# A change to a kernel

A Trainium2 kernel in raw Bass. Each change is traced through the code before it is run; then its result is given, and at the end why.

## The inputs

From the reference program:

~~~python
kernel_name = 'mk_recurrent_d2_jaxref_r4_c12e85'
~~~

The reference program's inputs, by name, type and shape:

~~~text
L0_attn_x: float32 [8, 512, 256]
L0_attn_Wq: float32 [256, 256]
L0_attn_Wk: float32 [256, 256]
L0_attn_Wv: float32 [256, 256]
L0_attn_norm_w: float32 [8, 32]
L0_attn_Wo: float32 [256, 256]
L0_attn_bo: float32 [256]
L0_attn_diff_weight: float32 []
L0_ffn_w_route: float32 [8, 256]
L0_ffn_compress: float32 [16, 256]
L0_ffn_routed: float32 [8, 256, 16]
L1_attn_W_in: float32 [3072, 256]
L1_attn_b_in: float32 [3072]
L1_attn_k_dist_emb: float32 [11, 64]
L1_attn_v_dist_emb: float32 [11, 64]
L1_attn_W_out: float32 [256, 1024]
L1_attn_b_out: float32 [256]
L1_ffn_theta: float32 [256, 256]
L1_ffn_phi: float32 [256, 256]
L1_ffn_theta_noise: float32 [256, 256]
L1_ffn_phi_noise: float32 [256, 256]
~~~

## The kernel

This version passes the check below. Parts that the changes do not touch are left out, as marked.

~~~python
from contextlib import ExitStack
import numpy as np
import concourse.bass as bass
from concourse import mybir
F32 = mybir.dt.float32
F32R = mybir.dt.float32r
I32 = mybir.dt.int32
ALU = mybir.AluOpType
ACT = mybir.ActivationFunctionType
X = mybir.AxisListType.X
P = 128
B, S, E = 8, 512, 256
KC = E // P
QT = S // P
# ... lines 15 to 38 left out
TOK = NS * B
TT = TOK // P
BLK = 32
NBLK = TOK // BLK
NEG = -1e30
class Semaphores:
    pass
def wait(eng, sem, value):
    if not (isinstance(value, int) and value <= 0):
        eng.wait_ge(sem, value)
def stand_alone(eng, passed):
    eng.sem_inc(passed, 1)
def over_batches(eng, body, before=1):
    for b in range(before):
        body(b)
    with eng.Fori(before, B - 1) as b:
        body(b)
    body(B - 1)
# ... lines 57 to 71 stand in the diff
    if prv:
        jobs += [((2, 3), "OT", b - 1, 0), ((2, 5), "OT", b - 1, 1), ((2, 7), "ZT", b - 1, 0)]
    jobs += [((2, 9), "M", 4 * b + 3, 0)]
    if prv:
        jobs += [((2, 11), "WF", b - 1, 0), ((2, 14), "WF", b - 1, 1)]
# ... lines 77 to 85 stand in the diff
              ("V", 0, 0), ("V", 0, 1), ("V", 0, 2), ("V", 0, 3), ("M", 0, 0)]
LAST_JOBS = [("TD", B - 1, 0)] + [("TA", B - 1, t) for t in range(QT)] + [("OT", B - 1, 0), ("OT", B - 1, 1),
             ("ZT", B - 1, 0)] + [("WF", B - 1, t) for t in range(QT)]
def layer0(nc, io, x1_dram):
    with ExitStack() as ctx:
        def sb(name, shape, dt=F32):
            return ctx.enter_context(nc.sbuf_tensor(name, shape, dt))
        def bank(name):
            return ctx.enter_context(nc.psum_tensor(name, [P, 512], F32))
        def sem(name):
            return ctx.enter_context(nc.semaphore(name))
        ident = sb("ident0", [P, P])
        wqk_h, wqk_l = sb("wqk_h", [P, KC, HALF, P], F32R), sb("wqk_l", [P, KC, HALF, P], F32R)
        wcat = sb("wcat", [P, KC, WCAT])
        wo = sb("wo", [P, KC, E])
        normw = sb("normw", [P, KC])
# ... lines 102 to 112 left out
        xt = sb("xt", [P, KC, S])
        xt_h, xt_l = sb("xt_h", [P, KC, S], F32R), sb("xt_l", [P, KC, S], F32R)
# ... lines 115 to 138 left out
        xr, x1o = sb("xr", [P, QT, E]), sb("x1o", [P, 2, E])
        s_bank = [bank("s_bank0"), bank("s_bank1"), bank("s_bank2")]
        t_bank = [bank("t_bank0"), bank("t_bank1")]
        a_bank = bank("a_bank0")
        d_bank = bank("d_bank")
        misc = bank("misc0")
        park = nc.dram_tensor("park", [2, P, S], F32).ap()
        m = Semaphores()
        m.w_load = sem("w_load0")
        m.wsplit = sem("wsplit0")
        m.x_load = sem("x_load0")
        m.stats = sem("stats0")
        m.aggr = sem("aggr0")
        m.veps_ok = sem("veps_ok0")
        m.rstd_ok = sem("rstd_ok0")
        m.xn_ok = sem("xn_ok0")
# ... lines 155 to 160 stand in the diff
        m.parked = sem("parked0")
        m.stacked = sem("stacked0")
        m.v_psum = sem("v_psum0")
        m.vnew_ok = sem("vnew_ok0")
        m.v_ok = sem("v_ok0")
        m.lc_ok = sem("lc_ok0")
        m.s_done = sem("s_done0")
        m.max_done = sem("max_done0")
        m.m_high = sem("m_high0")
        m.m_low = sem("m_low0")
        m.m_psum = sem("m_psum0")
        m.m_evac = sem("m_evac0")
        m.m_placed = sem("m_placed0")
        m.t_done = sem("t_done0")
        m.exp_done = sem("exp_done0")
        m.sum_ok = sem("sum_ok0")
# ... lines 177 to 199 left out
        m.z_ok = sem("z_ok0")
        m.zt_psum = sem("zt_psum0")
# ... lines 202 to 215 left out
        def drained(kind, i, k):
            return {"XT": (m.xt_low, KC * i + k + 1), "PROJ": (m.qk_low, i + 1), "V": (m.vnew_ok, QT * i + k + 1),
                    "M": (m.m_evac, i + 1), "TD": (m.recip_ok, i + 1), "TA": (m.an_ok, QT * i + k + 1),
                    "OT": (m.ot_evac, KC * i + k + 1), "ZT": (m.zt_evac, i + 1),
                    "WF": (m.wf_gate, QT * i + k + 1)}[kind]
# ... lines 221 to 223 left out
        def _(sp):
# ... lines 225 to 241 left out
            def fill_stacks(i, slot):
                sp.wait_ge(m.parked, 32 * i + 32)
                for r in range(4):
                    for side, stack, part in ((0, qst, r // 2), (1, kst, r % 2)):
                        src = park[part, 64 * side:64 * side + 64, :].rearrange("(h f) q -> f h q", f=F0)
# ... lines 247 to 260 left out
            def store_x1(b, t):
                sp.wait_ge(m.x1_ok, QT * b + t + 1)
                stand_alone(sp, m.sp_passed)
                sp.dma_start(x1_dram[t * P:(t + 1) * P, b, :], x1o[:, t % 2, :]).then_inc(m.x1_stored[t % 2], 16)
            for i in range(3):
                park_parts(i)
                fill_stacks(i, i)
            place_max(0, 0)
            def body(b):
                for hf, v_, kind, i, k in slots(b):
                    if kind == "START" and hf == 0:
                        if not (isinstance(b, int) and b >= B - 1):
                            load_x(b + 1)
                        if not (isinstance(b, int) and b < 1):
                            load_residual(b - 1)
                    if kind == "PROJ":
                        park_parts(i)
# ... lines 278 to 285 stand in the diff
                    if kind == "PROJ":
                        k = (3, 0, 1, 2)[hf]
                    if kind == "M":
                        k = (1, 2, 3, 0)[hf]
                    out.append((hf, v_, kind, i, k))
                return out
            over_batches(sp, body, 2)
            load_residual(B - 1)
            for t in range(QT):
                store_x1(B - 1, t)
            for stored in m.x1_stored:
                sp.wait_ge(stored, 16 * B * QT // 2)
        @block.tensor
        def _(pe):
            pe.wait_ge(m.wsplit, 2)
            pe.wait_ge(m.zeros, 2 * HALF)
            pe.wait_ge(m.which_ok, HALF)
            pe.wait_ge(m.fold, 5)
            def job(kind, i, k):
                if kind == "XT":
                    pe.wait_ge(m.xn_ok, QT * (i + 1))
                    for t in range(QT):
                        mm = pe.transpose(misc[:, t * P:(t + 1) * P], xn[:, t, k * P:(k + 1) * P], ident[:, :])
                    mm.then_inc(m.xt_psum, 1)
                if kind == "PROJ":
                    hf = k
                    n = 0
                    for kc in range(KC):
                        for w, x in ((wqk_h, xt_h), (wqk_h, xt_l), (wqk_l, xt_h)):
                            mm = pe.matmul(misc[:, :], w[:, kc, hf, :], x[:, kc, :], start=(n == 0), stop=(n == 5))
# ... lines 316 to 321 stand in the diff
                    mm.then_inc(m.v_psum, 1)
                if kind == "M":
                    pe.wait_ge(m.m_low, i + 1)
                    for c in range(QT):
                        mm = pe.matmul(misc[MROW:MROW + MROWS, c * P:(c + 1) * P],
                                       msplit[:, c, :, :].bitcast(F32).rearrange("p a h -> p (a h)"),
                                       ident[:, :], start=True, stop=True)
                    mm.then_inc(m.m_psum, 1)
                if kind == "TD":
                    pe.wait_ge(m.d_evac, i + 1)
                    for t in range(QT):
                        mm = pe.transpose(misc[:, t * P:(t + 1) * P], dt_[:, t * P:(t + 1) * P], ident[:, :])
                    mm.then_inc(m.td_psum, 1)
                if kind == "TA":
                    pe.wait_ge(m.a_evac, HALF * (i + 1))
                    for hf in range(HALF):
                        mm = pe.transpose(misc[:, hf * P:(hf + 1) * P], at[:, hf, k * P:(k + 1) * P], ident[:, :])
                    mm.then_inc(m.ta_psum, 1)
                if kind == "OT":
                    pe.wait_ge(m.o_ok, QT * (i + 1))
                    for t in range(QT):
                        mm = pe.transpose(misc[:, t * P:(t + 1) * P], o[:, t, k * P:(k + 1) * P], ident[:, :])
                    mm.then_inc(m.ot_psum, 1)
                if kind == "ZT":
                    pe.wait_ge(m.z_ok, i + 1)
                    for t in range(QT):
                        mm = pe.transpose(misc[:, t * P:(t + 1) * P], z[:, t, :, :].rearrange("p e r -> p (e r)"),
                                          ident[:, :])
                    mm.then_inc(m.zt_psum, 1)
                if kind == "WF":
                    for kc in range(KC):
                        pe.matmul(misc[:, 0:E], ot[:, kc, k * P:(k + 1) * P], wo[:, kc, :],
                                  start=(kc == 0), stop=(kc == KC - 1))
                    pe.matmul(misc[:, E:2 * E], zt[:, k * P:(k + 1) * P], routed[:, :],
# ... lines 356 to 392 left out
            def side(kind, i, k):
                nonlocal prev
                if prev is not None:
                    wait(pe, *drained(*prev))
                job(kind, i, k)
                prev = (kind, i, 0 if kind in ("PROJ", "M") else k)
            for kind, i, k in FIRST_JOBS[:-1]:
                side(kind, i, i if kind == "PROJ" else k)
            for n in range(LEAD):
                score_max(n, n % UNITS, n // UNITS, n // UNITS)
            side(*FIRST_JOBS[-1])
            def body(b):
                nonlocal prev
                last = isinstance(b, int) and b >= B - 1
                if not isinstance(b, int):
                    _, kind, i, k = layer0_jobs(b - 1)[-1]
                    prev = (kind, i, k)
                jobs = layer0_jobs(b)
                for hf in range(HALF):
                    for w in range(UNITS):
# ... lines 413 to 415 left out
                        if not (last and ahead >= HALF * UNITS):
                            score_max(g + LEAD, ahead % UNITS, ahead // UNITS % HALF, HALF * b + ahead // UNITS)
                        if w % 4 == 3:
# ... lines 419 to 421 left out
                            elif not (isinstance(b, int) and b < 1):
                                value_step(b - 1, (step + 16) // 4, (step + 16) % 4)
                        if w == 8:
                            if hf:
                                denominators(b, hf - 1)
                            elif not (isinstance(b, int) and b < 1):
                                denominators(b - 1, HALF - 1)
                        for (jh, jw), kind, i, k in jobs:
                            if (jh, jw) == (hf, w):
                                side(kind, i, (3, 0, 1, 2)[hf] if kind == "PROJ" else k)
# ... lines 432 to 435 left out
            for kind, i, k in LAST_JOBS:
                side(kind, i, k)
        @block.scalar
        def _(act):
            act.wait_ge(m.w_load, 16 * LOADS)
            act.activation(wqk_h[:, :, :, :], wqk, ACT.Copy).then_inc(m.wsplit, 1)
            def exp_tile(b, hf, w):
                g = HALF * UNITS * b + UNITS * hf + w
                act.wait_ge(m.t_done, g + 1)
                c, j = w // 4, w % 4
                if j == 0:
                    wait(act, m.a_done, 4 * (HALF * b + hf - 1) + c + 1)
                    wait(act, m.sum_ok, 3 * (HALF * b + hf - 1) + max(c, 1))
                act.activation(probs[:, c, j, :], t_bank[w % 2][:, :], ACT.Exp, scale=SCALE0).then_inc(m.exp_done, 1)
            def side(kind, i, k):
                if kind == "XT":
# ... lines 452 to 459 stand in the diff
                    wait(act, m.parked, 32 * i)
                    act.activation(qk_h[:, :], misc[:, :], ACT.Copy).then_inc(m.qk_high, 1)
                if kind == "V":
                    act.wait_ge(m.v_psum, QT * i + k + 1)
                    wait(act, m.lc_ok, i)
                    act.activation(vnew[:, k, :], misc[:, 0:WCAT], ACT.Copy).then_inc(m.vnew_ok, 1)
                if kind == "M":
                    act.wait_ge(m.m_psum, i + 1)
                    wait(act, m.m_placed, 16 * i)
                    act.activation(mrow[MROW:MROW + MROWS, :], misc[MROW:MROW + MROWS, :], ACT.Copy).then_inc(m.m_evac, 1)
                if kind == "DEV":
                    act.wait_ge(m.d_done, HALF * (i + 1))
                    wait(act, m.td_psum, i)
                    act.activation(dt_[:, :], d_bank[:, :], ACT.Copy).then_inc(m.d_evac, 1)
                if kind == "SQ":
                    act.wait_ge(m.o_ok, QT * i + k + 1)
                    if k == 0:
                        wait(act, m.ms_ok, i)
                        wait(act, m.wf_gate, QT * i)
                    act.activation(th[:, k, :], o[:, k, :], ACT.Square, accum_out=ss[:, k:k + 1]).then_inc(m.ss_ok, 1)
                if kind == "OT":
                    act.wait_ge(m.ot_psum, KC * i + k + 1)
                    wait(act, m.wf_psum, QT * i)
                    act.activation(ot[:, k, :], misc[:, :], ACT.Copy).then_inc(m.ot_evac, 1)
                if kind == "ZT":
                    act.wait_ge(m.zt_psum, i + 1)
                    act.activation(zt[:, :], misc[:, :], ACT.Copy).then_inc(m.zt_evac, 1)
                if kind == "WF":
                    act.wait_ge(m.wf_psum, QT * i + k + 1)
                    if k == 0:
                        act.wait_ge(m.ss_ok, QT * (i + 1))
                    act.activation(th[:, k, :], misc[:, E:2 * E], ACT.Tanh).then_inc(m.tanh_ok, 1)
                if kind == "GEXP":
                    act.wait_ge(m.gate_d, i + 1)
                    act.activation(gs[:, 5, :], gs[:, 4, :], ACT.Exp).then_inc(m.gate_e, 1)
            for kind, i, k in FIRST_JOBS:
                side(kind, i, k)
            def body(b):
                first = isinstance(b, int) and b < 1
                jobs = layer0_jobs(b)
                for hf in range(HALF):
                    for w in range(UNITS):
                        exp_tile(b, hf, w)
                        if w == 8:
                            if hf:
                                act.wait_ge(m.a_done, 4 * (HALF * b + hf))
                                if hf == 1:
                                    wait(act, m.ta_psum, QT * b)
                                act.activation(at[:, hf - 1, :], a_bank[:, :], ACT.Copy).then_inc(m.a_evac, 1)
                            elif not first:
                                act.wait_ge(m.a_done, 16 * b)
# ... lines 511 to 523 stand in the diff
            side("DEV", B - 1, 0)
            for kind, i, k in LAST_JOBS:
                side(kind, i, k)
                if kind == "TA":
                    side("SQ", i, k)
        @block.vector
        def _(dve):
            for i in range(HALF):
                dve.memset(qst[i][STACK:MROW, :, :].bitcast(F32), 0.0).then_inc(m.zeros, 1)
                dve.memset(kst[i][STACK:MROW, :, :].bitcast(F32), 0.0).then_inc(m.zeros, 1)
            dve.memset(mhalf[:, :], -0.5).then_inc(m.mhalf_ok, 1)
            def norm_stats(b, tiles):
                dve.wait_ge(m.x_load, 16 * (b + 1))
                for t in tiles:
                    dve.bn_stats(stat[:, t, :], xb[:, t, :]).then_inc(m.stats, 1)
            def norm_ends(b):
# ... lines 540 to 544 left out
            def normalise(b, tiles):
                dve.wait_ge(m.rstd_ok, b + 1)
                wait(dve, m.xt_psum, KC * b)
                for t in tiles:
                    ins = dve.tensor_scalar(xn[:, t, :], xb[:, t, :], mv[:, t, 0:1], rstd[:, t:t + 1],
                                            ALU.subtract, ALU.mult)
                    ins.then_inc(m.xn_ok, 1)
            norm_stats(0, range(QT))
# ... lines 553 to 559 left out
            normalise(0, range(QT))
            dve.tensor_scalar(one_dw[:, :], dw[:, :], -1.0, 1.0, ALU.mult, ALU.add).then_inc(m.fold, 1)
# ... lines 562 to 572 left out
            def side(kind, i, k):
                if kind == "XT":
                    dve.wait_ge(m.xt_high, KC * i + k + 1)
                    dve.tensor_tensor(xt_l[:, k, :], misc[:, :], xt_h[:, k, :].bitcast(F32),
                                      ALU.subtract).then_inc(m.xt_low, 1)
                if kind == "PROJ":
                    dve.wait_ge(m.qk_high, i + 1)
                    wait(dve, m.parked, 32 * i)
                    dve.tensor_tensor(qk_l[:, :], misc[:, :], qk_h[:, :].bitcast(F32), ALU.subtract).then_inc(m.qk_low, 1)
# ... lines 582 to 593 left out
                if kind == "TD":
                    dve.wait_ge(m.td_psum, i + 1)
                    dve.reciprocal(rec[:, :, :, :].rearrange("p t s h -> p t h s"),
                                   misc[:, :].rearrange("p (t h s) -> p t h s", t=QT, h=HG)[:, :, :, 0:HALF]
# ... lines 598 to 603 left out
                if kind == "TA":
# ... lines 605 to 610 left out
                    dve.tensor_tensor(an[:, :, :, :], misc[:, :].rearrange("p (s h e) -> p s h e", s=HALF, h=HG),
# ... lines 612 to 614 left out
                    maps = an[:, :, :, :].rearrange("p (g i) h e -> p g i (h e)", g=2)
                    dve.tensor_tensor(o[:, k, :].rearrange("p (g n) -> p g n", g=2), maps[:, :, 0, :],
                                      maps[:, :, 1, :], ALU.add).then_inc(m.o_ok, 1)
                if kind == "WF":
                    dve.wait_ge(m.tanh_ok, QT * i + k + 1)
                    dve.wait_ge(m.rms_ok, i + 1)
                    wait(dve, m.x1_ok, QT * (i - 1) + k + 1)
                    dve.scalar_tensor_tensor(s_[:, k, :], misc[:, 0:E], rms[:, k:k + 1], bo[:, :],
                                             op0=ALU.mult, op1=ALU.add).then_inc(m.s_ok, 1)
                    dve.scalar_tensor_tensor(g_[:, k, :], th[:, k, :], 1.0, misc[:, E:2 * E],
                                             op0=ALU.add, op1=ALU.mult).then_inc(m.wf_gate, 1)
            GATES = 17
            def wide(k):
                return gs[:, k, :].unsqueeze(2).to_broadcast([P, QT, NE])
            def gate(b):
                lg = lc[:, :, 0:NE]
# ... lines 631 to 637 stand in the diff
                    dve.tensor_tensor(gt[:, 0, :, :], src, wide(top), ALU.is_equal).then_inc(m.gate, 1)
                    dve.wait_ge(m.gate, n + 2)
                    dve.tensor_tensor(gt[:, 0, :, :], gt[:, 0, :, :], w8, ALU.mult).then_inc(m.gate, 1)
                    dve.wait_ge(m.gate, n + 3)
                    dve.tensor_reduce(gs[:, num, :], gt[:, 0, :, :], X, ALU.max).then_inc(m.gate, 1)
                    dve.wait_ge(m.gate, n + 4)
                    dve.tensor_tensor(gt[:, hot, :, :], gt[:, 0, :, :], wide(num), ALU.is_equal).then_inc(m.gate, 1)
                    dve.wait_ge(m.gate, n + 5)
                    n = n + 5
                    if top == 0:
                        dve.scalar_tensor_tensor(gt[:, 2, :, :], gt[:, 1, :, :], -3e38, lg,
                                                 op0=ALU.mult, op1=ALU.add).then_inc(m.gate, 1)
                        dve.wait_ge(m.gate, n + 1)
                        n = n + 1
                dve.tensor_tensor(gs[:, 4, :], gs[:, 2, :], gs[:, 0, :], ALU.subtract).then_inc(m.gate_d, 1)
            def gate_end(b):
                n = GATES * b + 11
                dve.wait_ge(m.gate_e, b + 1)
                dve.tensor_scalar(gs[:, 6, :], gs[:, 5, :], 1.0, None, ALU.add).then_inc(m.gate, 1)
                dve.wait_ge(m.gate, n + 1)
                dve.reciprocal(gs[:, 7, :], gs[:, 6, :]).then_inc(m.gate, 1)
                dve.wait_ge(m.gate, n + 2)
                dve.tensor_tensor(gs[:, 6, :], gs[:, 5, :], gs[:, 7, :], ALU.mult).then_inc(m.gate, 1)
                dve.tensor_tensor(gt[:, 4, :, :], gt[:, 1, :, :], wide(7), ALU.mult).then_inc(m.gate, 1)
                dve.wait_ge(m.gate, n + 4)
                dve.tensor_tensor(gt[:, 5, :, :], gt[:, 3, :, :], wide(6), ALU.mult).then_inc(m.gate, 1)
                dve.wait_ge(m.gate, n + 5)
# ... lines 665 to 670 stand in the diff
                ins.then_inc(m.z_ok, 1)
            for kind, i, k in FIRST_JOBS[:-1]:
                side(kind, i, k)
            side("VCOPY", 0, 0)
            for n in range(LEAD):
                max_tile(n, n % UNITS, n // UNITS % 2)
                if n == UNITS - 1:
                    side("MS", 0, 0)
            def body(b):
                first = isinstance(b, int) and b < 1
                last = isinstance(b, int) and b >= B - 1
                jobs = layer0_jobs(b)
                for hf in range(HALF):
                    for w in range(UNITS):
                        ahead = hf * UNITS + w + LEAD
                        if not (last and ahead >= HALF * UNITS):
# ... lines 687 to 705 stand in the diff
                                side(kind, i, k)
            over_batches(dve, body, 2)
            for kind, i, k in LAST_JOBS:
                side(kind, i, k)
        @block.gpsimd
        def _(pool):
            def rstd_of(b):
                pool.wait_ge(m.aggr, QT * (b + 1))
                wait(pool, m.xn_ok, QT * b)
                stand_alone(pool, m.pool_passed)
                pool.tensor_scalar(veps[:, :], mv[:, :, 1], LN_EPS, None, ALU.add).then_inc(m.veps_ok, 1)
                pool.wait_ge(m.veps_ok, b + 1)
                pool.tensor_tensor(rstd[:, :], veps[:, :], mhalf[:, :], ALU.pow).then_inc(m.rstd_ok, 1)
            def add_chunk(b, hf, c):
                y = HALF * b + hf
                pool.wait_ge(m.exp_done, UNITS * y + HG * (c + 1))
                if c == 1:
                    wait(pool, m.d_done, y - 1)
                else:
# ... lines 725 to 730 stand in the diff
                stand_alone(pool, m.pool_passed)
                pool.tensor_scalar(ms[:, :], ss[:, :], 1.0 / E, EPS32, ALU.mult, ALU.add).then_inc(m.ms_ok, 1)
                pool.wait_ge(m.ms_ok, b + 1)
                pool.tensor_tensor(rms[:, :], ms[:, :], mhalf[:, :], ALU.pow).then_inc(m.rms_ok, 1)
            def residual(b, k):
                pool.wait_ge(m.wf_gate, QT * b + k + 1)
                pool.tensor_tensor(g_[:, k, :], s_[:, k, :], g_[:, k, :], ALU.mult).then_inc(m.prod_ok, 1)
                pool.wait_ge(m.prod_ok, QT * b + k + 1)
                if k == 0:
                    pool.wait_ge(m.xr_load, 16 * (b + 1))
                wait(pool, m.x1_stored[k % 2], 16 * (QT // 2 * b + k // 2))
                pool.tensor_tensor(x1o[:, k % 2, :], xr[:, k, :], g_[:, k, :], ALU.add).then_inc(m.x1_ok, 1)
# ... lines 743 to 748 stand in the diff
                if not last:
                    rstd_of(b + 1)
                if not first:
                    add_chunk(b - 1, 3, 3)
                for hf in range(HALF):
# ... lines 754 to 760 stand in the diff
                        if (hf, c) == (2, 3) and not first:
                            for k in range(1, QT):
                                residual(b - 1, k)
            over_batches(pool, body, 2)
            add_chunk(B - 1, 3, 3)
            rms_of(B - 1)
            for k in range(QT):
                residual(B - 1, k)
def layer1_steps():
    steps = [("V", k) for k in range(2 * TT)] + [("Q", 0), ("K", 0)]
    for hp in range(HP):
        if hp + 1 < HP:
            steps += [("Q", hp + 1), ("K", hp + 1)]
        steps += [("S", hp)]
        if hp < TT:
# ... lines 776 to 782 left out
def layer1(nc, io, x1_dram, out):
    with ExitStack() as ctx:
# ... lines 785 to 788 left out
        def sem(name):
            return ctx.enter_context(nc.semaphore(name))
# ... lines 791 to 809 left out
        xt = sb("xt1", [P, KC, TOK])
        xt_h, xt_l = sb("xt_h1", [P, KC, TOK], F32R), sb("xt_l1", [P, KC, TOK], F32R)
# ... lines 812 to 835 left out
        misc = banks("misc1")[:, 0, :]
# ... lines 837 to 860 left out
        m.xt_low = sem("xt_low1")
# ... lines 862 to 866 left out
        m.v_psum = sem("v_psum1")
# ... lines 868 to 906 left out
        def drained(kind, i, k):
            return {"V": (m.v_ok, 2 * TT * i + k + 1), "Q": (m.qk_ok, 2 * HP * i + 2 * k + 1),
                    "K": (m.qk_ok, 2 * HP * i + 2 * k + 2), "F": (m.sq_ok, TT * i + k + 1),
                    "W": (m.so_ok, TT * i + k + 1), "R": (m.r_evac, i + 1), "XT": (m.xt_low, KC * i + k + 1),
# ... lines 911 to 917 left out
        def _(sp):
# ... lines 919 to 938 left out
            def body(i):
# ... lines 940 to 942 left out
                if not (isinstance(i, int) and i >= NT1 - 1):
# ... lines 944 to 953 left out
        def _(pe):
            pe.wait_ge(m.b_load, 16 * BLOADS)
            for hp in range(HP):
                for kc in range(KC):
                    pe.matmul(misc[:, kc * P + 2 * NREL * hp:kc * P + 2 * NREL * (hp + 1)],
# ... lines 959 to 982 left out
            def transposes(i):
                pe.wait_ge(m.xn_ok, i + 1)
                for kc in range(KC):
                    misc_free()
                    for t in range(TT):
                        mm = pe.transpose(misc[:, t * P:(t + 1) * P], xn[:, t, kc * P:(kc + 1) * P], ident[:, :])
                    mm.then_inc(m.xt_psum, 1)
                    prev_misc[0] = ("XT", i, kc)
            def free_pr(i, kind, k):
# ... lines 992 to 994 left out
                elif not (isinstance(i, int) and i < 1):
# ... lines 996 to 998 left out
            def body(i):
                last = isinstance(i, int) and i >= NT1 - 1
                if not isinstance(i, int):
                    prev_misc[0] = ("PD", i - 1, 0)
                misc_free()
                pe.wait_ge(m.xt_low, KC * (i + 1))
                for t in range(TT):
                    for kc in range(KC):
                        mm = pe.matmul(misc[:, t * P:(t + 1) * P], xt[:, kc, t * P:(t + 1) * P],
# ... lines 1008 to 1010 left out
                for kind, k in steps:
                    if kind == "V":
                        t, half = k // 2, k % 2
                        c = 2 * H1 * D1 + 512 * half
                        three(free_pr(i, kind, k),
                              lambda kc: xt_h[:, kc, t * P:(t + 1) * P], lambda kc: xt_l[:, kc, t * P:(t + 1) * P],
                              lambda kc: win_h[:, kc, c:c + 512], lambda kc: win_l[:, kc, c:c + 512], m.v_psum)
                    if kind in ("Q", "K"):
                        c = H1 * D1 * (kind == "K") + P * k
                        three(free_pr(i, kind, k),
                              lambda kc: win_h[:, kc, c:c + P], lambda kc: win_l[:, kc, c:c + P],
                              lambda kc: xt_h[:, kc, :], lambda kc: xt_l[:, kc, :], m.qk_psum)
                    if kind == "F":
                        three(free_pr(i, kind, k),
                              lambda kc: xt_h[:, kc, k * P:(k + 1) * P], lambda kc: xt_l[:, kc, k * P:(k + 1) * P],
# ... lines 1026 to 1062 left out
                if not last:
# ... lines 1064 to 1066 left out
                for t in range(TT):
                    mm = pe.transpose(misc[:, t * P:(t + 1) * P], pd[:, t, :, :].rearrange("p h r -> p (h r)"), ident[:, :])
# ... lines 1069 to 1076 left out
        def _(act):
            act.wait_ge(m.w_load, 16)
            act.activation(win_h[:, :, :].rearrange("p k n -> p (k n)"), work[:, :], ACT.Copy).then_inc(m.w_high, 1)
# ... lines 1080 to 1084 left out
            act.activation(cs_h[:, :, :], cs, ACT.Copy).then_inc(m.cs_high, 1)
            act.wait_ge(m.g_psum, 1)
            act.activation(gk[:, :, :, :].rearrange("p k h r -> p (k h r)"), misc[:, 0:KC * P], ACT.Copy).then_inc(m.g_ok, 1)
            act.activation(ud[:, :], fin[:, 0:E], ACT.Copy).then_inc(m.g_ok, 1)
            act.activation(beta[:, :, :].rearrange("p h r -> p (h r)"), o_ps[:, 0, 0:P], ACT.Copy).then_inc(m.g_ok, 1)
            def transposed(i):
                for kc in range(KC):
                    act.wait_ge(m.xt_psum, KC * i + kc + 1)
                    if kc == 0:
                        wait(act, m.qk_psum, 2 * HP * i)
                        wait(act, m.f_psum, TT * i)
                        wait(act, m.v_psum, 2 * TT * i)
                        wait(act, m.r_psum, i)
                    act.activation(xt[:, kc, :], misc[:, :], ACT.Copy)
                    act.activation(xt_h[:, kc, :], misc[:, :], ACT.Copy).then_inc(m.xt_high, 1)
# ... lines 1100 to 1104 left out
            def body(i):
                last = isinstance(i, int) and i >= NT1 - 1
                for kind, k in steps:
                    if kind in ("Q", "K"):
                        side = int(kind == "K")
                        n = 2 * HP * i + 2 * k + side
# ... lines 1111 to 1113 left out
                        act.activation((qt, kt)[side][:, k % 2, :], bank, ACT.Identity,
                                       bias=bqk[:, HP * side + k:HP * side + k + 1]).then_inc(m.qk_ok, 1)
# ... lines 1116 to 1122 left out
                    if kind == "AV":
# ... lines 1124 to 1128 left out
                        act.activation(ot[:, k, :], o_ps[:, k % 2, :], ACT.Copy).then_inc(m.ot_ok, 1)
# ... lines 1130 to 1134 left out
                if not last:
                    transposed(i + 1)
                act.wait_ge(m.pd_psum, i + 1)
                act.activation(pdt[:, :], misc[:, :], ACT.Copy).then_inc(m.pdt_ok, 1)
            over_batches(act, body)
        @block.vector
        def _(dve):
# ... lines 1142 to 1148 left out
            for a in range(2):
                ops = [lambda: dve.tensor_tensor(ang[a], ang[a], noise[a], ALU.add),
                       lambda: dve.tensor_scalar(turns[a], ang[a], float(1 / (2 * np.pi)), ROUND, ALU.mult, ALU.add),
                       lambda: dve.tensor_scalar(turns[a], turns[a], ROUND, None, ALU.subtract)]
                ops += [(lambda c: lambda: dve.scalar_tensor_tensor(ang[a], turns[a], -c, ang[a], op0=ALU.mult, op1=ALU.add))(c)
# ... lines 1154 to 1172 left out
            def norm_stats(i):
                dve.wait_ge(m.x_load, 16 * (i + 1))
                for t in range(TT):
                    dve.bn_stats(stat[:, t, :], xb[:, t, :]).then_inc(m.stats, 1)
                dve.wait_ge(m.stats, TT * (i + 1))
                wait(dve, m.veps_ok, i)
                stand_alone(dve, m.dve_passed)
                for t in range(TT):
                    dve.bn_aggr(mv[:, t, :], stat[:, t, :]).then_inc(m.aggr, 1)
            def normalise(i):
                dve.wait_ge(m.rstd_ok, i + 1)
                wait(dve, m.xt_psum, KC * i)
                for t in range(TT):
                    ins = dve.tensor_scalar(xn[:, t, :], xb[:, t, :], mv[:, t, 0:1], rstd[:, t:t + 1],
                                            ALU.subtract, ALU.mult)
                ins.then_inc(m.xn_ok, 1)
            def low_parts(i):
                for kc in range(KC):
                    dve.wait_ge(m.xt_high, KC * i + kc + 1)
                    dve.tensor_tensor(xt_l[:, kc, :], misc[:, :], xt_h[:, kc, :].bitcast(F32),
                                      ALU.subtract).then_inc(m.xt_low, 1)
            def key_distances(i):
                dve.wait_ge(m.r_psum, i + 1)
                wait(dve, m.r_sum, NREL * i)
                dve.tensor_tensor(r15[:, :, :, NREL - 1:], misc[:, :].rearrange("p (t h r) -> p t h r", t=TT, h=H1),
                                  beta[:, :, :].unsqueeze(1).to_broadcast([P, TT, H1, NREL]), ALU.add).then_inc(m.r_evac, 1)
                dve.wait_ge(m.r_evac, i + 1)
                dve.tensor_copy(r15[:, :, :, 0:NREL - 1], r15[:, :, :, 2 * NREL - 2:NREL - 1:-1]).then_inc(m.r_flip, 1)
            def own_keys(i, s):
# ... lines 1202 to 1206 left out
                else:
                    dve.wait_ge(m.r_sum, NREL * i + s)
                    dve.scalar_tensor_tensor(rt[:, :, :, :], src, own[:, s:s + 1], rt[:, :, :, :],
                                             op0=ALU.mult, op1=ALU.add).then_inc(m.r_sum, 1)
            def scores(i, k):
# ... lines 1212 to 1217 left out
                dve.tensor_tensor(a, s_ps[:, :, 0:TT * BLK].rearrange("p h (t k) -> p h t k", t=TT),
                                  rm[:, :, 2 * k:2 * k + 2, :].rearrange("p t h k -> p h t k"), ALU.add).then_inc(m.sc_ok, 1)
# ... lines 1220 to 1224 left out
            def probabilities(i, k):
# ... lines 1226 to 1229 left out
                dve.tensor_reduce(ec[:, k % 2, :, :, :].rearrange("p h t s -> p (h t) s"),
                                  e.rearrange("p h t (n s) -> p (h t) s n", n=4), X, ALU.add).then_inc(m.ec_ok, 1)
                dve.wait_ge(m.ec_ok, n + 1)
                dve.tensor_reduce(sm[:, k % 2, :, :], ec[:, k % 2, :, :, :], X, ALU.add).then_inc(m.sm_ok, 1)
# ... lines 1234 to 1249 left out
            def by_distance(i):
# ... lines 1251 to 1254 left out
                for s in range(NREL):
                    wait(dve, m.p15_sum, NREL * i + s)
                    dst = p15[:, :, :, NREL - 1 - s:2 * NREL - 1 - s]
                    dve.scalar_tensor_tensor(dst, pc[:, :, :, :], own[:, s:s + 1], dst,
                                             op0=ALU.mult, op1=ALU.add).then_inc(m.p15_sum, 1)
# ... lines 1260 to 1262 left out
                dve.tensor_tensor(pd[:, :, :, 1:], p15[:, :, :, NREL:], p15[:, :, :, NREL - 2::-1], ALU.add).then_inc(m.pd_ok, 1)
            def output(i, t):
# ... lines 1265 to 1271 left out
                dve.tensor_tensor(so[:, t % 2, :], bank[:, 0:E], bout[:, :], ALU.add).then_inc(m.so_ok, 1)
# ... lines 1273 to 1278 left out
                dve.tensor_tensor(so[:, t % 2, :], so[:, t % 2, :], xr[:, t, :], ALU.add).then_inc(m.x2_ok, 1)
            norm_stats(0)
            normalise(0)
            low_parts(0)
            def body(i):
                last = isinstance(i, int) and i >= NT1 - 1
                key_distances(i)
                for k in range(2 * TT):
                    dve.wait_ge(m.v_psum, 2 * TT * i + k + 1)
# ... lines 1288 to 1290 left out
                    dve.tensor_tensor(v[:, t, 512 * half:512 * (half + 1)], pr[:, through_pr.index(("V", k)) % 2, :],
                                      bv[:, 512 * half:512 * (half + 1)], ALU.add).then_inc(m.v_ok, 1)
                    own_keys(i, k)
                for k in range(HP):
# ... lines 1295 to 1297 left out
                    if k == 1 and not last:
                        norm_stats(i + 1)
                    if k == 3 and not last:
                        normalise(i + 1)
# ... lines 1302 to 1304 left out
                dve.scalar_tensor_tensor(q2[:, :, :], th[:, :, :], 1.0, q2[:, :, :], op0=ALU.add,
                                         op1=ALU.mult).then_inc(m.gate_ok, 1)
                dve.wait_ge(m.gate_ok, i + 1)
                if not last:
# ... lines 1309 to 1313 left out
        def _(pool):
            pool.wait_ge(m.consts_ok, 2)
            pool.wait_ge(m.x_load, 16)
            def rstd_of(i):
# ... lines 1318 to 1320 left out
                pool.tensor_scalar(veps[:, :], mv[:, :, 1], LN_EPS, None, ALU.add).then_inc(m.veps_ok, 1)
# ... lines 1322 to 1325 left out
            def body(i):
                last = isinstance(i, int) and i >= NT1 - 1
                pool.wait_ge(m.r_sum, NREL * (i + 1))
                wait(pool, m.sc_ok, HP * i)
                for t in range(TT):
                    pool.tensor_tensor(rm[:, t, :, :].rearrange("p h (n s) -> p h n s", n=4),
                                       rt[:, t, :, :].unsqueeze(2).to_broadcast([P, H1, 4, NREL]),
                                       apart[:, :].rearrange("p (n s) -> p n s", n=4).unsqueeze(1).to_broadcast([P, H1, 4, NREL]),
                                       ALU.add).then_inc(m.rm_ok, 1)
                for t in range(TT):
# ... lines 1336 to 1338 left out
                    pool.tensor_tensor(q2[:, t, :], sq[:, t % 2, 0:E], sq[:, t % 2, E:2 * E], ALU.add).then_inc(m.q2_ok, 1)
                if not last:
# ... lines 1341 to 1411 left out
~~~

## The check

Each version is built for the chip and then run in the instruction-level simulator with its race detector on. The run must end, and the outputs must be finite and agree with the reference within bounds. A version can fail by a data race, a semaphore race, a deadlock, NaN or inf, wrong values, a read of memory that it has not written, or a refusal by the build. The simulator fills memory that was never written with NaN and refuses most reads of bytes that still belong to an earlier tile. The race detector takes semaphore waits and drains, with what follows from them, as order. Queue order serves between TensorE's matmuls and transposes, except in the row-tile case below; on another engine it does not order a compute instruction's write after an earlier compute instruction's read, whatever the distance. It also counts as data races, when nothing orders them, two engines on one PSUM bank and 32-partition quadrant, reads included; two matmuls from different row tiles of one tiling mode into one bank and quadrant; and two Pool instructions in which different Q7 cores both read or both write the same 16 partitions, the cores being counted from each operand's start partition. A wait on an engine's compute instruction covers its earlier compute instructions. Most reads of SBUF or PSUM bytes last written under another tensor's name are refused, padding included.

## Change 1, to the kernel above

~~~diff
--- before.py
+++ after.py
@@ -57,15 +57,12 @@
 def layer0_jobs(b):
     nxt = not (isinstance(b, int) and b >= B - 1)
     prv = not (isinstance(b, int) and b < 1)
-    jobs = [((0, 1), "PROJ", 4 * b + 3, 0)]
+    jobs = [((0, 1), "PROJ", 4 * b + 3, 0), ((0, 9), "M", 4 * b + 1, 0)]
     if nxt:
-        jobs += [((0, 6), "XT", b + 1, 0)]
-    jobs += [((0, 9), "M", 4 * b + 1, 0)]
-    if nxt:
-        jobs += [((0, 11), "XT", b + 1, 1)]
+        jobs += [((0, 11), "XT", b + 1, 0), ((0, 13), "XT", b + 1, 1)]
     if prv:
-        jobs += [((0, 14), "TD", b - 1, 0), ((1, 0), "TA", b - 1, 0), ((1, 2), "TA", b - 1, 1),
-                 ((1, 4), "TA", b - 1, 2), ((1, 6), "TA", b - 1, 3)]
+        jobs += [((0, 15), "TD", b - 1, 0), ((1, 1), "TA", b - 1, 0), ((1, 3), "TA", b - 1, 1),
+                 ((1, 5), "TA", b - 1, 2), ((1, 7), "TA", b - 1, 3)]
     jobs += [((1, 9), "M", 4 * b + 2, 0)]
     if nxt:
         jobs += [((1, 11), "PROJ", 4 * b + 4, 0), ((1, 14), "V", b + 1, 0), ((2, 0), "PROJ", 4 * b + 5, 0)]
@@ -77,9 +74,9 @@
     if nxt:
         jobs += [((3, 1), "PROJ", 4 * b + 6, 0)]
     if prv:
-        jobs += [((3, 4), "WF", b - 1, 2), ((3, 6), "WF", b - 1, 3)]
+        jobs += [((3, 4), "WF", b - 1, 2), ((3, 7), "WF", b - 1, 3)]
     if nxt:
-        jobs += [((3, 9), "M", 4 * b + 4, 0), ((3, 11), "V", b + 1, 1), ((3, 13), "V", b + 1, 2),
+        jobs += [((3, 10), "M", 4 * b + 4, 0), ((3, 12), "V", b + 1, 1), ((3, 14), "V", b + 1, 2),
                  ((3, 15), "V", b + 1, 3)]
     return jobs
 FIRST_JOBS = [("XT", 0, 0), ("XT", 0, 1), ("PROJ", 0, 0), ("PROJ", 1, 0), ("PROJ", 2, 0),
@@ -155,6 +152,7 @@
         m.xt_psum = sem("xt_psum0")
         m.xt_high = sem("xt_high0")
         m.xt_low = sem("xt_low0")
+        m.xt_sum = sem("xt_sum0")
         m.proj_psum = sem("proj_psum0")
         m.qk_high = sem("qk_high0")
         m.qk_low = sem("qk_low0")
@@ -278,8 +276,10 @@
                         fill_stacks(i, k)
                     if kind == "M":
                         place_max(i, k)
-                    if kind == "WF":
+                    if kind == "WF" and k < QT - 1:
                         store_x1(i, k)
+                if not (isinstance(b, int) and b < 1):
+                    store_x1(b - 1, QT - 1)
             def slots(b):
                 out = [(0, -1, "START", 0, 0)]
                 for (hf, v_), kind, i, k in layer0_jobs(b):
@@ -316,6 +316,8 @@
                             n += 1
                     mm.then_inc(m.proj_psum, 1)
                 if kind == "V":
+                    if k == 0:
+                        pe.wait_ge(m.xt_sum, i + 1)
                     for kc in range(KC):
                         mm = pe.matmul(misc[:, 0:WCAT], xt[:, kc, k * P:(k + 1) * P], wcat[:, kc, :],
                                        start=(kc == 0), stop=(kc == KC - 1))
@@ -452,8 +454,7 @@
                     act.wait_ge(m.xt_psum, KC * i + k + 1)
                     if k == 0:
                         wait(act, m.proj_psum, 4 * i)
-                        wait(act, m.v_psum, QT * i)
-                    act.activation(xt[:, k, :], misc[:, :], ACT.Copy)
+                        wait(act, m.xt_sum, i)
                     act.activation(xt_h[:, k, :], misc[:, :], ACT.Copy).then_inc(m.xt_high, 1)
                 if kind == "PROJ":
                     act.wait_ge(m.proj_psum, i + 1)
@@ -511,13 +512,13 @@
                                 act.activation(at[:, 3, :], a_bank[:, :], ACT.Copy).then_inc(m.a_evac, 1)
                         if (hf, w) == (0, 10) and not first:
                             side("DEV", b - 1, 0)
-                        if hf == 2 and w == 15:
+                        if hf == 2 and w == 2:
                             side("GEXP", b, 0)
                         for (jh, jw), kind, i, k in jobs:
                             if (jh, jw) == (hf, w):
                                 side(kind, i, k)
-                        if not first and hf == 1 and w in (2, 4, 6, 8):
-                            side("SQ", b - 1, (w - 2) // 2)
+                        if not first and hf == 1 and w in (3, 5, 7, 9):
+                            side("SQ", b - 1, (w - 3) // 2)
             over_batches(act, body, 2)
             act.wait_ge(m.a_done, 16 * B)
             act.activation(at[:, 3, :], a_bank[:, :], ACT.Copy).then_inc(m.a_evac, 1)
@@ -631,7 +632,7 @@
                 w8 = rank8[:, :].unsqueeze(1).to_broadcast([P, QT, NE])
                 n = GATES * b
                 dve.wait_ge(m.lc_ok, b + 1)
-                wait(dve, m.zt_psum, b)
+                wait(dve, m.z_ok, b)
                 for src, top, num, hot in ((lg, 0, 1, 1), (gt[:, 2, :, :], 2, 3, 3)):
                     dve.tensor_reduce(gs[:, top, :], src, X, ALU.max).then_inc(m.gate, 1)
                     dve.wait_ge(m.gate, n + 1)
@@ -665,6 +666,7 @@
                 dve.tensor_tensor(gt[:, 6, :, :], gt[:, 4, :, :], gt[:, 5, :, :], ALU.add).then_inc(m.gate, 1)
             def gated(b):
                 dve.wait_ge(m.gate, GATES * (b + 1))
+                wait(dve, m.zt_psum, b)
                 for t in range(QT):
                     ins = dve.tensor_tensor(z[:, t, :, :], gt[:, 6, t, :].unsqueeze(2).to_broadcast([P, NE, R]),
                                             lc[:, t, NE:NE + R].unsqueeze(1).to_broadcast([P, NE, R]), ALU.mult)
@@ -687,19 +689,19 @@
                             max_tile(HALF * UNITS * b + ahead, ahead % UNITS, ahead // UNITS % 2)
                         if w == 7 and not (last and hf == 3):
                             side("MS", HALF * b + hf + 1, (hf + 1) % 2)
-                        if hf == 0 and w < 2 and not last:
-                            norm_stats(b + 1, (2 * w, 2 * w + 1))
-                        if (hf, w) == (0, 1) and not last:
+                        if hf == 0 and w in (0, 2) and not last:
+                            norm_stats(b + 1, (w, w + 1))
+                        if (hf, w) == (0, 3) and not last:
                             norm_ends(b + 1)
-                        if hf == 0 and w in (4, 5) and not last:
-                            normalise(b + 1, (2 * w - 8, 2 * w - 7))
+                        if hf == 0 and w in (6, 9) and not last:
+                            normalise(b + 1, (0, 1) if w == 6 else (2, 3))
                         if (hf, w) == (0, 8) and not first:
                             side("VCOPY", b, 0)
-                        if (hf, w) == (2, 12):
+                        if (hf, w) == (1, 14):
                             gate(b)
                         if (hf, w) == (3, 8):
                             gate_end(b)
-                        if (hf, w) == (3, 11):
+                        if (hf, w) == (3, 13):
                             gated(b)
                         for (jh, jw), kind, i, k in jobs:
                             if (jh, jw) == (hf, w):
@@ -725,6 +727,11 @@
                     pool.wait_ge(m.sum_ok, 3 * y + c - 1)
                 before = probs[:, 0, :, :] if c == 1 else sums[:, hf % 2, :, :]
                 pool.tensor_tensor(sums[:, hf % 2, :, :], before, probs[:, c, :, :], ALU.add).then_inc(m.sum_ok, 1)
+            def add_parts(b):
+                pool.wait_ge(m.xt_low, KC * (b + 1))
+                wait(pool, m.v_psum, QT * b)
+                pool.tensor_tensor(xt[:, :, :], xt_h[:, :, :].bitcast(F32), xt_l[:, :, :].bitcast(F32),
+                                   ALU.add).then_inc(m.xt_sum, 1)
             def rms_of(b):
                 pool.wait_ge(m.ss_ok, QT * (b + 1))
                 wait(pool, m.wf_gate, QT * b)
@@ -743,6 +750,7 @@
             pool.wait_ge(m.mhalf_ok, 1)
             pool.wait_ge(m.x_load, 16)
             rstd_of(0)
+            add_parts(0)
             def body(b):
                 first = isinstance(b, int) and b < 1
                 last = isinstance(b, int) and b >= B - 1
@@ -754,7 +762,9 @@
                     for c in range(1, 4):
                         if (hf, c) != (3, 3):
                             add_chunk(b, hf, c)
-                        if (hf, c) == (1, 1) and not first:
+                        if (hf, c) == (1, 1) and not last:
+                            add_parts(b + 1)
+                        if (hf, c) == (1, 2) and not first:
                             rms_of(b - 1)
                         if (hf, c) == (2, 2) and not first:
                             residual(b - 1, 0)
~~~

### Trace

1. The hunks, in order.
   - `layer0_jobs`: XT moves to (0,11)/(0,13), TD to (0,15), TA to (1,1),(1,3),(1,5),(1,7). WF k=3 goes to (3,7), M 4b+4 to (3,10), V to (3,12),(3,14),(3,15).
   - Semaphores: new `m.xt_sum`.
   - SP: the store for WF k=3 moves to the end of the body.
   - PE V: waits `xt_sum` at k=0.
   - ACT XT: the `xt` copy goes, and the `v_psum` wait becomes `xt_sum`.
   - ACT: GEXP from (2,15) to (2,2); SQ to w 3,5,7,9 of hf 1.
   - DVE gate: waits `z_ok`; `gated` gains the `zt_psum` wait.
   - DVE schedule: norm_stats at w 0,2, norm_ends at 3, normalise at 6,9, gate at (1,14), gated at (3,13).
   - Pool: new `add_parts` writes `xt`, called in the prologue and at (1,1); `rms_of` moves to (1,2).

2. Job order on PE. `side` waits for `drained(*prev)` before reusing `misc`, so the list must be issued in order. The batch now reads PROJ (0,1), M (0,9), XT (0,11), XT (0,13), TD (0,15), TA (1,1)...(1,7), M (1,9): ascending. The tail reads PROJ (3,1), WF (3,4), WF (3,7), M (3,10), V (3,12),(3,14),(3,15). The last entry with `nxt` is still V k=3, so the loop's `layer0_jobs(b - 1)[-1]` gives ("V", b, 3), which matches. ACT and DVE go through the same list. Closed.

3. Is `add_parts` legal? It is a Pool `tensor_tensor` add of `xt_h` and `xt_l`, both SBUF [128, KC, S] bitcast to F32, into `xt` (F32, SBUF). No PSUM operand appears. All operands start at one partition, so each Q7 core keeps to its own 16 partitions. The value is high part plus residue, and the residue's rounding is tiny beside the F32 result; V's projection keeps essentially its accuracy.

4. Who writes the bytes before the first read? Prologue: Pool runs `rstd_of(0)`, then `add_parts(0)` waits `xt_low >= 2`. DVE increments `xt_low` after `xt_high` from ACT for each k, so both halves of both tensors are written. `xt_sum` becomes 1, and PE's V(0,0) waits `xt_sum >= 1`. DVE's two XT sides come first in FIRST_JOBS and need nothing of `add_parts`. No cycle.

5. Is `xt` overwritten under V? In body b Pool runs `add_parts(b+1)`, waiting `v_psum >= 4(b+1)`. For b=0 that is 4, all of V(0,·) from FIRST_JOBS. For b=3 it is 16; V(3,3) was issued at (3,15) of batch 2. The read by PE has completed by that wait. Closed.

6. Are `xt_h` and `xt_l` overwritten under Pool? ACT XT(i,0) waits `proj_psum >= 4i` and `xt_sum >= i`. For i=1 this is 4 and 1: PROJ 3 at (0,1) of batch 0, and `add_parts(0)`. ACT then writes `xt_h`; DVE writes `xt_l` only after `xt_high >= 2i+1`, hence after the same waits. The removed `v_psum` wait protected `xt`, which ACT no longer writes; Pool has it now.

7. Does PE at (1,14) block for ever on `xt_sum >= b+2`? Pool reaches `add_parts(b+1)` after `add_chunk(b,1,1)`, which needs `exp_done` 16(4b+1)+8, the exponential of (1,7), and `d_done >= 4b`, PE's denominators at (0,8). `xt_low >= 2(b+2)` needs DVE's XT at (0,13). All precede PE's (1,14). ACT at (1,7) waits only earlier units. Closed.

8. Normalisation. w=0 gives tiles 0,1; w=2 gives 2,3; `norm_ends` at (0,3) follows all four. Pool's `rstd_of(b+1)` waits `aggr >= 4(b+2)` at the top of its body. It now delays `add_chunk(b-1,3,3)` until DVE's (0,3). That chunk is needed by denominators at (0,8) and by ACT's exponential at (0,12), whose `sum_ok` is 12b. DVE reaches (0,3) without either. `normalise` at (0,6) does (0,1), at (0,9) does (2,3); `xn_ok` increments inside the loop, 4 per batch, so XT at (0,11) is fed. The internal waits of `norm_ends` are left out; its position after all stats is kept.

9. TD and TA. DEV on ACT at (0,10) feeds TD at (0,15). ACT at (1,8) waits `ta_psum >= 4b` before rewriting `at`; TA k=3 is now at (1,7) on PE. PE issues it before the unit of (1,8), needing DVE's TA k=2 at (1,5). SQ k at w=3+2k waits `o_ok` from DVE's TA k at w=1+2k, two units earlier. No circle. `rms_of(b-1)` runs after `add_chunk(b,1,2)`, needing ACT's (1,11), by when SQ k=3 at (1,9) is issued; DVE's WF at (2,11) gets `rms_ok`.

10. Gate. `gate(b)` at (1,14) needs `lc_ok >= b+1`, from VCOPY at (0,8), or the prologue for b=0. Does it overwrite values still in use? `gt` and `gs` were last read by `gate_end(b-1)` and `gated(b-1)`; `z_ok >= b` is the last increment of `gated(b-1)` and covers the earlier DVE work. `gs[:,4]` is read by GEXP(b-1), whose `gate_e` was awaited in `gate_end(b-1)`. The 17 counts stay 11+6. GEXP at (2,2) waits `gate_d`, issued by DVE at (1,14) without needing a later ACT result. `lc` stays until VCOPY(b+1) in the next batch; VCOPY's own waits are left out, but its place relative to gate and gated keeps the same order.

11. `z`. `gated(b)` writes z after `zt_psum >= b`, which is ZT(b-1) at (2,7) of batch b, ahead of (3,13). The overwrite is ordered. ZT(b) reads after `z_ok >= b+1`. Closed.

12. SP. Stores k=0,1,2 run in slots, k=3 after `place_max(4b+4)`. Does anyone need k=3 sooner? `residual(b,1)` waits `x1_stored[1] >= 16·2b`, i.e. the k=3 store of batch b-1, made at the end of SP's body b; Pool asks in body b+1. `residual(b-1,3)` needs only the k=1 store. DVE's WF k=3 at (3,7) feeds it. Only one store per `x1_stored` semaphore is in flight, because `x1_ok` of k=3 follows the wait on k=1. Body 0 skips it; body B-1 stores B-2's k=3, then the tail stores B-1. Each (b,t) is stored once, in order of `x1_ok`. Putting `place_max` before that store only removes a block.

13. M 4b+4 at (3,10): `prev` is WF k=3, drained through `wf_gate` by DVE at (3,7). DVE's `gate_end` at (3,8) waits GEXP from (2,2). PE needs the placed maximum only in the next batch, and SP places it without waiting for k=3. Closed.

14. PSUM. With one ACT copy gone, ACT reads `misc`, increments `xt_high`, DVE then reads, `xt_low` frees the bank. The Trainium skill's PSUM page says two engines on one bank and quadrant collide even on reads; here they are serial.

15. Weighing. No fault was met. The riskiest new access is Pool's write of `xt` against PE's V reads and its reads of `xt_h`/`xt_l` against the next XT; `wait(pool, m.v_psum, QT * b)` and `wait(act, m.xt_sum, i)` close them. What remains is in lines left out (slots, VCOPY, norm_ends). The forecast is a pass.

Verdict before the run: it passes the check (chance of passing: 85 in 100).

### Result

The version passed the check.

## Why change 1 passed

A near version deadlocked:

~~~text
DeadlockException: Deadlock detected!
simulate(): machine quiescent with 14 timeline(s) still parked — deadlock:
  Core 0: ACT waits for PE, PE waits for ACT.
  The program has branches, so an instruction said to be still to come may never run.
  Core 0: ACT is stuck at I-3149 (Activation, kernel.py:509): ta_psum0 (Sem137) is 3 and must be >= 4. PE I-1245 (Matmult, kernel.py:339) would add 1, but comes 11 instructions after I-1231, where PE is stuck; 12 more instructions would add to it.
[cut]
~~~

From that version to this one (the hunks that bear on the fault; 9 others are left out):

~~~diff
--- before.py
+++ after.py
@@ -60,24 +60,22 @@
     jobs = [((0, 1), "PROJ", 4 * b + 3, 0), ((0, 9), "M", 4 * b + 1, 0)]
     if nxt:
-        jobs += [((0, 11), "XT", b + 1, 0), ((0, 14), "XT", b + 1, 1)]
+        jobs += [((0, 11), "XT", b + 1, 0), ((0, 13), "XT", b + 1, 1)]
     if prv:
-        jobs += [((1, 0), "TD", b - 1, 0), ((1, 2), "TA", b - 1, 0), ((1, 4), "TA", b - 1, 1),
-                 ((1, 6), "TA", b - 1, 2)]
+        jobs += [((0, 15), "TD", b - 1, 0), ((1, 1), "TA", b - 1, 0), ((1, 3), "TA", b - 1, 1),
+                 ((1, 5), "TA", b - 1, 2), ((1, 7), "TA", b - 1, 3)]
     jobs += [((1, 9), "M", 4 * b + 2, 0)]
+    if nxt:
+        jobs += [((1, 11), "PROJ", 4 * b + 4, 0), ((1, 14), "V", b + 1, 0), ((2, 0), "PROJ", 4 * b + 5, 0)]
     if prv:
-        jobs += [((1, 11), "TA", b - 1, 3)]
-    if nxt:
-        jobs += [((1, 13), "PROJ", 4 * b + 4, 0), ((2, 0), "V", b + 1, 0), ((2, 2), "PROJ", 4 * b + 5, 0)]
-    if prv:
-        jobs += [((2, 5), "OT", b - 1, 0), ((2, 7), "OT", b - 1, 1)]
+        jobs += [((2, 3), "OT", b - 1, 0), ((2, 5), "OT", b - 1, 1), ((2, 7), "ZT", b - 1, 0)]
     jobs += [((2, 9), "M", 4 * b + 3, 0)]
     if prv:
-        jobs += [((2, 11), "ZT", b - 1, 0), ((2, 13), "WF", b - 1, 0), ((3, 0), "WF", b - 1, 1)]
+        jobs += [((2, 11), "WF", b - 1, 0), ((2, 14), "WF", b - 1, 1)]
     if nxt:
-        jobs += [((3, 2), "PROJ", 4 * b + 6, 0)]
+        jobs += [((3, 1), "PROJ", 4 * b + 6, 0)]
     if prv:
-        jobs += [((3, 5), "WF", b - 1, 2), ((3, 7), "WF", b - 1, 3)]
+        jobs += [((3, 4), "WF", b - 1, 2), ((3, 7), "WF", b - 1, 3)]
     if nxt:
-        jobs += [((3, 9), "M", 4 * b + 4, 0), ((3, 11), "V", b + 1, 1), ((3, 13), "V", b + 1, 2),
+        jobs += [((3, 10), "M", 4 * b + 4, 0), ((3, 12), "V", b + 1, 1), ((3, 14), "V", b + 1, 2),
                  ((3, 15), "V", b + 1, 3)]
     return jobs
~~~

The tightest place is ACT's unit (1, 8). There `wait(act, m.ta_psum, QT * b)` holds the copy into `at[:, hf - 1, :]` until PE has finished all four TA transposes of the previous batch.

This version's `((1, 7), "TA", b - 1, 3)` puts the last one on PE just before unit (1, 8). It waits for DVE's TA k=2, placed at (1, 5), so nothing it needs lies behind ACT's copy.

The near version placed `((1, 11), "TA", b - 1, 3)` three units after that wait. Its run stopped with `ta_psum0` at 3 against 4. The missing PE increment came 11 instructions after the point where PE was stuck, and PE waited for ACT. The message does not print PE's wait; likely it is an exponential or evacuation that ACT issues only after the blocked copy.

The rule comes from the code and the message: an increment that one engine awaits must not sit, in the other's program order, behind a wait on work after that point.

The `xt` traffic is ordered too. `add_parts` waits `xt_low` and `v_psum`, ACT's next XT waits `xt_sum`, and PE's V at k=0 waits `xt_sum`. The add uses SBUF operands only.

The trace in hindsight. Steps 1 to 14 hold. Step 15 is wrong on one point: it counts `slots` among the lines left out, though the whole function is printed, its head in the diff. Step 9 decided it: it tied `ta_psum >= 4b` at ACT's (1,8) to TA k=3 at PE's (1,7) and closed the circle. Step 15 ranks the `xt` accesses as riskiest instead, though the near run shows the job table as the place that broke. The recounted values agree: `sum_ok` 12b, `exp_done` 16(4b+1)+8, 11+6 gate steps, `x1_stored[1]` 32b. Step 8's need of the chunk by denominators and step 13's time of PE's need for the maximum rested on left-out lines. The pass settles in the simulator the doubts over VCOPY and `norm_ends`; it does not prove the chip.

To carry over. When jobs move in a shared schedule, check each wait that counts a whole group, such as `ta_psum` at ACT's (1, 8), against the slot of the group's last job on the other engine.
